# A change to a kernel

A Trainium2 kernel in raw Bass. Each change is traced through the code before it is run; then its result is given, and at the end why.

## The inputs

From the reference program:

~~~python
kernel_name = 'mk_seq_preln_d1_jaxref_r8_355e80'
_drawn_inputs = setup_inputs
def setup_inputs(seed: int=0):
    np.random.seed(seed)
    _w = jnp.asarray
    def _L0_attn_setup():
        import jax, jax.numpy as jnp
        import numpy as np
        D_MODEL = 128
        N_HEADS = 16
        D_K = D_MODEL // N_HEADS
        IDX_HEADS = 4
        IDX_DIM = 64
        TOP_K = 64
        ROPE_BASE = 1250
        NEG_INF = -1e+30
        def _rope(x):
            b, s, h, d = x.shape
            inv_freq = 1.0 / ROPE_BASE ** (jnp.arange(0, d, 2, dtype=jnp.float32) / d)
            t = jnp.arange(s, dtype=jnp.float32)
            freqs = jnp.outer(t, inv_freq)
            cos = jnp.cos(freqs)[None, :, None, :]
            sin = jnp.sin(freqs)[None, :, None, :]
            x1, x2 = (x[..., ::2], x[..., 1::2])
            o1 = x1 * cos - x2 * sin
            o2 = x2 * cos + x1 * sin
            return jnp.stack([o1, o2], axis=-1).reshape(b, s, h, d).astype(x.dtype)
        key = jax.random.key(seed)
        ks = jax.random.split(key, 6)
        B, S, D = (2, 256, D_MODEL)
        sd = 1.0 / np.sqrt(D)
        return {'x': jax.random.normal(ks[0], (B, S, D), jnp.float32), 'qkv_w': jax.random.uniform(ks[1], (3 * D, D), jnp.float32, -sd, sd), 'wo_w': jax.random.uniform(ks[2], (D, D), jnp.float32, -sd, sd), 'iq_w': jax.random.uniform(ks[3], (IDX_HEADS * IDX_DIM, D), jnp.float32, -sd, sd), 'ik_w': jax.random.uniform(ks[4], (IDX_DIM, D), jnp.float32, -sd, sd), 'iw_w': jax.random.uniform(ks[5], (IDX_HEADS, D), jnp.float32, -sd, sd)}
    _L0_attn_in = _L0_attn_setup()
    def _L0_ffn_setup():
        import jax, jax.numpy as jnp
        import numpy as np
        N_EMBD = 128
        N_STATE = 512
        key = jax.random.key(seed)
        k_x, k_w1, k_b1, k_w2, k_b2 = jax.random.split(key, 5)
        x = jax.random.normal(k_x, (4, 256, N_EMBD), dtype=jnp.float32)
        w1 = jax.random.normal(k_w1, (N_EMBD, N_STATE), dtype=jnp.float32) * (1.0 / np.sqrt(N_EMBD))
        b1 = jax.random.normal(k_b1, (N_STATE,), dtype=jnp.float32) * 0.02
        w2 = jax.random.normal(k_w2, (N_STATE, N_EMBD), dtype=jnp.float32) * (1.0 / np.sqrt(N_STATE))
        b2 = jax.random.normal(k_b2, (N_EMBD,), dtype=jnp.float32) * 0.02
        return {'x': x, 'w1': w1, 'b1': b1, 'w2': w2, 'b2': b2}
    _L0_ffn_in = _L0_ffn_setup()
    _d = {'L0_attn_x': _L0_attn_in['x'], 'L0_attn_qkv_w': _L0_attn_in['qkv_w'], 'L0_attn_wo_w': _L0_attn_in['wo_w'], 'L0_attn_iq_w': _L0_attn_in['iq_w'], 'L0_attn_ik_w': _L0_attn_in['ik_w'], 'L0_attn_iw_w': _L0_attn_in['iw_w'], 'L0_ffn_w1': _L0_ffn_in['w1'], 'L0_ffn_b1': _L0_ffn_in['b1'], 'L0_ffn_w2': _L0_ffn_in['w2'], 'L0_ffn_b2': _L0_ffn_in['b2']}
    _x0 = _d['L0_attn_x']
    _d['L0_attn_x'] = jax.random.normal(jax.random.fold_in(jax.random.key(seed), 1), (4, 1024, 128), dtype=_x0.dtype)
    del _x0
    return _d
def setup_inputs(seed=0):
    import zlib
    import numpy as np
    out = dict(_drawn_inputs(seed))
    spreads = {}
    factors = {'L0_ffn_b1': 5.116, 'L0_ffn_b2': 3.331}
    for name, (base, spread) in spreads.items():
        noise = np.random.default_rng([zlib.crc32(name.encode()), seed]).standard_normal(out[name].shape)
        drawn = base * np.exp(spread * noise) if base else spread * noise
        out[name] = jnp.asarray(drawn.astype(out[name].dtype))
    for name, factor in factors.items():
        out[name] = (out[name] * factor).astype(out[name].dtype)
    return out
~~~

## The kernel

This version passes the check below. Parts that the changes do not touch are left out, as marked.

~~~python
from contextlib import ExitStack
import concourse.bass as bass
from concourse import mybir
F32 = mybir.dt.float32
BF16 = mybir.dt.bfloat16
ALU = mybir.AluOpType
ACT = mybir.ActivationFunctionType
AX = mybir.AxisListType
P = 128
BANK = 512
B, S, D = 4, 1024, 128
HEADS, DK = 16, 8
IH, ID = 4, 64
TOPK = 64
STATE = 512
HG, HL = 4, 4
TILES = S // P
GROUPS = S // BANK
PARTS = 3
KROWS = PARTS * PARTS * DK
KC = KROWS + PARTS
# ... lines 22 to 28 left out
STEPS = [(hg, g, j) for hg in range(HG) for g in range(GROUPS) for j in range(4 * g + 4)]
CHUNKS = [(i, c, min(BANK, P * (i + 1) - c), h)
          for i in range(TILES) for c in range(0, P * (i + 1), BANK) for h in range(IH)]
NSTEP, NCHUNK, NPAIR = len(STEPS), len(CHUNKS), 2 * len(STEPS)
assert NSTEP == NCHUNK == 48
NGRP = HG * GROUPS
HALF_CHUNKS = 16
GROUP_END = [k for k in range(NSTEP) if k + 1 == NSTEP or STEPS[k + 1][:2] != STEPS[k][:2]]
def span(k):
    _, g, j = STEPS[k]
    t0 = max(P * j, BANK * g)
    return t0, BANK * (g + 1) - t0
# ... lines 41 to 47 stand in the diff
COST_SUM = sum(PAIR_COST)
def windows(first, last):
    return [first + (last - first) * sum(PAIR_COST[:p]) / COST_SUM for p in range(PAIRS + 1)]
def chunk_times(start, lead):
    times = []
    for c, (i, _, _, _) in enumerate(CHUNKS):
        p = i // 2
        mine = [x for x, ch in enumerate(CHUNKS) if ch[0] // 2 == p]
# ... lines 56 to 61 stand in the diff
    start = windows(0.0, 0.93)
    chunks_at = [[] for _ in range(NSTEP)]
    for c, aim in enumerate(chunk_times(start, 0.02)):
        if aim >= 0.0:
# ... lines 66 to 72 stand in the diff
        events.setdefault((p, min(ROUNDS, r)), []).append((what, n))
    return chunks_at, events
SLOTS = 4
FIRST = 2
def plan_first():
    slots = SLOTS * (GROUPS * B - FIRST)
    start = windows(0.10, 0.85)
    chunks_at = [[] for _ in range(slots)]
    for c, aim in enumerate(chunk_times(start, 0.0)):
# ... lines 82 to 88 left out
CHUNKS_AT, EVENTS = plan_batch()
FIRST_CHUNKS, FIRST_ROUNDS = plan_first()
QK_DMAS = 3 + 5
INDEX_DMAS = 6 + 4
class Chain:
    def __init__(self, eng, sem):
        self.eng, self.sem, self.count = eng, sem, 0
# ... lines 96 to 98 left out
    def wait(self, behind=0):
        if self.count > behind:
            self.eng.wait_ge(self.sem, self.count - behind)
# ... lines 102 to 104 left out
    def step(self):
        self.count += 1
        self.eng.sem_inc(self.sem, 1)
        self.wait()
    def restart(self):
        self.count = 0
        self.eng.sem_clear(self.sem)
class Selection:
    def __init__(self, nc, ctx, iw_all):
        def sb(name, shape, dt):
            return ctx.enter_context(nc.sbuf_tensor(name, shape, dt))
        def sem(name):
            return ctx.enter_context(nc.semaphore(name))
# ... lines 118 to 125 left out
        self.hidden = sb("hidden", [P, TILES, S], BF16)
        self.dots_ps = ctx.enter_context(nc.psum_tensor("dots_ps", [P, 2, BANK], F32))
        self.s_iqk = [sem(f"index_operands_loaded{r}") for r in range(2)]
        self.s_dots = sem("dots_ready")
        self.s_relu = sem("relu_ready")
        self.s_relu_used = sem("relu_used")
        self.s_index = sem("index_ready")
        self.s_sel = sem("selected")
    def load(self, sp, t, b):
        for half in range(2):
            n = BANK * (half + 1)
            for combo, pair in enumerate(((0, 0), (1, 1), (0, 2))):
                for lo, part in enumerate(pair):
                    src = t["iq_parts"][b, part, :, :, BANK * half:BANK * (half + 1)]
                    sp.dma_start(self.iq_op[ID * lo:ID * lo + ID, half, combo],
                                 src.rearrange("h d t -> d h t")).then_inc(self.s_iqk[half], 16)
# ... lines 142 to 145 left out
    def dots(self, pe, n, c):
        i, c0, wd, h = CHUNKS[c]
        half = i // 4
        if c == 0:
            pe.wait_ge(self.s_iqk[0], 16 * INDEX_DMAS * n + 16 * INDEX_DMAS)
        if c == HALF_CHUNKS:
            pe.wait_ge(self.s_iqk[1], 16 * INDEX_DMAS * n + 16 * INDEX_DMAS)
        if c >= 2 or not isinstance(n, int):
            pe.wait_ge(self.s_relu, NCHUNK * n + c - 1)
        qc = slice(P * (i % 4), P * (i % 4) + P)
        for m, kc in enumerate((0, 0, 1)):
            last = self.nc.tensor.matmul(self.dots_ps[:, c % 2, 0:wd], self.iq_op[:, half, m, h, qc],
                                         self.ik_op[:, half, kc, c0:c0 + wd], start=(m == 0), stop=(m == 2))
        last.then_inc(self.s_dots, 1)
    def keep_positive(self, act, n, c):
        i, c0, wd, h = CHUNKS[c]
        act.wait_ge(self.s_dots, NCHUNK * n + c + 1)
        if c >= 4 or not isinstance(n, int):
            act.wait_ge(self.s_relu_used, NCHUNK * n + c - 3)
        self.nc.scalar.activation(self.relu[:, c % 4, 0:wd], self.dots_ps[:, c % 2, 0:wd],
                                  ACT.Relu).then_inc(self.s_relu, 1)
# ... lines 167 to 169 left out
    def combine(self, pool, chain, n, c):
        nc = self.nc
        i, c0, wd, h = CHUNKS[c]
        dst = self.index[:, i % RING, c0:c0 + wd]
        weight = self.iw_cur[:, i, h:h + 1]
        if h == 0 and c0 == 0 and (i >= RING or not isinstance(n, int)):
            pool.wait_ge(self.s_sel, TILES * n + i - RING + 1)
        pool.wait_ge(self.s_relu, NCHUNK * n + c + 1)
# ... lines 178 to 181 left out
        else:
            chain.link(nc.gpsimd.tensor_scalar(r, r, weight, 0.0, ALU.mult, ALU.add))
            pool.wait_ge(self.s_relu_used, NCHUNK * n + c)
# ... lines 185 to 222 left out
def project_and_select_first(nc, t, ident, identb, sel, v_all, iw_all, q_op, k_op, bound, s_init, s_qk):
    with ExitStack() as ctx:
        def sb(name, shape, dt):
            return ctx.enter_context(nc.sbuf_tensor(name, shape, dt))
# ... lines 227 to 422 left out
            def turned(n):
                if n >= 2:
                    act.wait_ge(s_mm, NPROD * (n - 1))
                act.wait_ge(s_t, n + 1)
                nc.scalar.copy(xT[:, n % 2], ps[:, 0]).then_inc(s_xT, 1)
# ... lines 428 to 475 left out
        def _(pool):
# ... lines 477 to 499 left out
            nc.gpsimd.memset(q_op[64:KC, 1], 0.0).then_inc(s_init, 1)
# ... lines 501 to 524 left out
        def _(pe):
# ... lines 526 to 529 left out
            def turn(n):
# ... lines 531 to 533 left out
                for j in range(NT):
                    last = nc.tensor.transpose(ps[:, 0, P * j:P * (j + 1)], xn[:, j], ident[:])
                last.then_inc(s_t, 1)
# ... lines 537 to 542 left out
            for n in range(NA):
# ... lines 544 to 559 left out
                for e in range(2):
                    for j in range(2):
                        tile = 2 * e + j
                        last = nc.tensor.matmul(ps[:, 1 + e, (P + IH) * j:(P + IH) * (j + 1)],
                                                xT[:, n % 2, P * tile:P * (tile + 1)],
                                                w[:, COL["v"]:COL["v"] + P + IH], start=True, stop=True)
                    last.then_inc(s_mm, 1)
                pe.wait_ge(s_rc, 2 * n + 2)
                pe.wait_ge(s_sq, 2 * n + 2)
                for m in range(2 * NT):
                    last = nc.tensor.matmul(ps[:, 3, HEADS * m:HEADS * (m + 1)],
                                            squares[:, m // NT, P * (m % NT):P * (m % NT + 1)], head_of[:],
                                            start=True, stop=True)
                last.then_inc(s_nm, 1)
# ... lines 574 to 581 left out
            for a in range(2):
                last = nc.tensor.transpose(ps[0:HEADS, 1, P * a:P * (a + 1)], peak2[:, a], ident[:])
            last.then_inc(s_pt, 1)
            pe.wait_ge(s_pk, 2)
            nc.tensor.matmul(ps[0:1, 2, 0:HEADS], peak_product[:], ident[0:HEADS, 0:HEADS], start=True,
                             stop=True).then_inc(s_hb, 1)
def attend_all(nc, t, ident, identb, sel, v_all, q_op, k_op, bound, s_qk, ffn):
    with ExitStack() as ctx:
        def sb(name, shape, dt):
# ... lines 591 to 596 stand in the diff
        probs = sb("probs", [P, PB, HL, BANK], F32)
# ... lines 598 to 613 stand in the diff
        s_hid = [sem("hidden_t_even_ready"), sem("hidden_t_odd_ready")]
        s_v = sem("values_placed")
        s_sc = sem("logits_ready")
        s_p = sem("probs_ready")
        s_pv = sem("pv_done")
        s_mask = sem("weights_masked")
        s_oc = sem("out_copied")
        s_ot = sem("out_turned")
        s_norm = sem("normalised")
        s_ms = sem("max_logits_ready")
        s_mt = sem("max_taken")
        s_mtop = sem("maxima_ready")
        s_mturn = sem("maxima_turned")
        s_neg = sem("neg_parts_ready")
        s_cl = sem("max_rows_loaded")
        s_st = sem("rows_stored")
        s_chv = sem("vector_chain")
        s_chp = sem("pool_chain")
# ... lines 632 to 658 stand in the diff
                    if hg == 2 and index:
                        next_index(b + 2)
            with sp.Fori(0, B - 2) as b:
                batch(b, True, True)
            batch(B - 2, True, False)
            ffn.load_weights(sp, t)
            sp.wait_ge(s_st, 16)
            for half in range(2):
                ffn.load_rows(sp, t, 0, half)
            batch(B - 1, False, False)
# ... lines 669 to 693 stand in the diff
                        nc.tensor.matmul(bank, q_op[0:KROWS, r, hl, P * i:P * (i + 1)],
                                         k_op[0:KROWS, r, hl, c0:c0 + wd], start=True, stop=False,
                                         skip_group_check=True)
                        for j in range(c0 // P, (c0 + wd) // P):
                            last = nc.tensor.matmul(bank[:, P * j - c0:P * j - c0 + P],
                                                    hidden_t[:, j, P * i:P * (i + 1)], identb[:],
# ... lines 700 to 712 stand in the diff
                    for e in range(2):
                        if 2 * p + e < hidden_heads:
                            nc.tensor.matmul(pair[:, e, 0:wd], identb[:], hidden_t[:, j, t0:t0 + wd],
                                             start=True, stop=False)
                    for e in range(2):
                        last = nc.tensor.matmul(pair[:, e, 0:wd], k_op[:, r, 2 * p + e, P * j:P * (j + 1)],
                                                q_op[:, r, 2 * p + e, t0:t0 + wd],
                                                start=(2 * p + e >= hidden_heads), stop=True)
                    last.then_inc(s_sc, 1)
            def weigh(b, k, masked=False):
                hg, g, j = STEPS[k]
                t0, wd = span(k)
                n = GROUPS * hg + g
                if k == 0:
                    pe.wait_ge(s_v, b + 1)
                if j == 0 and not (isinstance(b, int) and b == 0 and n == 0):
# ... lines 729 to 797 stand in the diff
                last_batch(B - 1, False)
        @block.scalar
        def _(act):
            def exponents(b, k, banks=2):
                t0, wd = span(k)
                act.wait_ge(s_pv, NSTEP * b + max(k - PB + 1, 0))
                for p in range(2):
                    act.wait_ge(s_sc, NPAIR * b + 2 * k + p + 1)
                    nc.scalar.activation(probs[:, k % PB, 2 * p:2 * p + 2, 0:wd],
                                         pair_banks[(2 * k + p) % banks][:, :, 0:wd],
                                         ACT.Exp, scale=LOGIT_SCALE).then_inc(s_p, 1)
            def copy_out(b, n):
# ... lines 810 to 842 stand in the diff
        def _(pool):
            chain = Chain(pool, s_chp)
            chain.link(nc.gpsimd.memset(v_op[:, :, :, DK:VW], 0.0))
            nc.gpsimd.memset(v_op[:, :, :, DK:DK + 1], 1.0).then_inc(s_fill, 1)
            pool.wait_ge(s_fill, 1)
            def place_values(b):
                pool.wait_ge(s_pv, NSTEP * b)
                nc.gpsimd.tensor_copy(v_op[:, :, :, 0:DK],
                                      v_all[:, bass.ds(TILES * b, TILES), :].rearrange("p j (h d) -> p j h d", h=HEADS)
                                      ).then_inc(s_v, 1)
            def store(b):
                pool.wait_ge(s_norm, NGRP * b + NGRP)
                pool.dma_start(t["rows"][b], rows_out[:]).then_inc(s_st, 16)
            with pool.Fori(0, B - 1) as b:
                place_values(b)
                sel.begin_combine(chain, b + 1)
                for c in range(NCHUNK):
                    sel.combine(pool, chain, b + 1, c)
                store(b)
            place_values(B - 1)
            store(B - 1)
        @block.vector
        def _(dve):
# ... lines 866 to 894 stand in the diff
                exact_chain.link(nc.vector.tensor_copy(neg_parts[:, 1], neg[:, 1]))
                nc.vector.tensor_tensor(neg_parts[:, 2], neg[:, 1], neg_parts[:, 1],
                                        ALU.subtract).then_inc(s_neg, 1)
            def normalise(b, n):
                hg, g = n // GROUPS, n % GROUPS
                dve.wait_ge(s_ot, NGRP * b + n + 1)
                if n == 0 and not (isinstance(b, int) and b == 0):
                    dve.wait_ge(s_st, 16 * b)
                src = ps_t[:].rearrange("p (c h v) -> p c h v", c=4, h=HL)
                chain.link(nc.vector.reciprocal(recip[:], src[:, :, :, DK]))
# ... lines 905 to 943 stand in the diff
FFN_DMAS = 5
class FinishInputs:
    def __init__(self, nc, ctx):
        def sb(name, shape):
            return ctx.enter_context(nc.sbuf_tensor(name, shape, F32))
# ... lines 949 to 958 left out
    def load_rows(self, sp, t, b, half):
        rows = t["rows"][b, :, self.NT * half:self.NT * (half + 1)]
        sp.dma_start(self.orow[:, half], rows).then_inc(self.s_x[half], 16)
        sp.dma_start(self.xs[:, half], t["x"][b, half]).then_inc(self.s_x[half], 16)
    def load_weights(self, sp, t):
        for dst, name in ((self.wo, "wo"), (self.w1, "w1"), (self.b1, "b1"), (self.w2, "w2"), (self.b2, "b2")):
            sp.dma_start(dst[:], t[name]).then_inc(self.s_w, 16)
def finish_all(nc, t, ident, ffn):
    with ExitStack() as ctx:
        def sb(name, shape, dt):
            return ctx.enter_context(nc.sbuf_tensor(name, shape, dt))
        def sem(name):
            return ctx.enter_context(nc.semaphore(name))
# ... lines 972 to 985 left out
        ps = ctx.enter_context(nc.psum_tensor("psf", [P, 8, BANK], F32))
# ... lines 987 to 989 left out
        s_x2 = sem("x2_ready")
# ... lines 991 to 998 left out
        s_y = sem("ffn_products")
        s_res = sem("result_ready")
        s_st = sem("result_stored")
        s_ch = sem("vector_chain_f")
# ... lines 1003 to 1019 stand in the diff
            def turn_attn(b, half):
                n = 2 * b + half
                pe.wait_ge(s_x[half], 32 * b + 32)
                pe.wait_ge(s_oT, n)
                for j in range(NT):
                    last = nc.tensor.transpose(ps[:, 0, P * j:P * (j + 1)], orow[:, half, j], ident[:])
                last.then_inc(s_ot, 1)
            def project(n):
                pe.wait_ge(s_x2, n)
                pe.wait_ge(s_oT, n + 1)
                for j in range(NT):
                    last = nc.tensor.matmul(ps[:, 1, P * j:P * (j + 1)], oT[:, P * j:P * (j + 1)], wo[:],
                                            start=True, stop=True)
                last.then_inc(s_pr, 1)
            def turn_xn(n):
                pe.wait_ge(s_xT, n)
                pe.wait_ge(s_xn, n + 1)
                for j in range(NT):
                    last = nc.tensor.transpose(ps[:, 2, P * j:P * (j + 1)], xn[:, j], ident[:])
                last.then_inc(s_t, 1)
            def batch(b, more):
                for half in range(2):
                    n = 2 * b + half
                    pe.wait_ge(s_g, NH * n)
                    pe.wait_ge(s_xT, n + 1)
# ... lines 1045 to 1056 stand in the diff
                        for m in range(NH):
# ... lines 1058 to 1063 stand in the diff
                project(half)
            turn_xn(0)
            with pe.Fori(0, B - 1) as b:
                batch(b, True)
            batch(B - 1, False)
        @block.scalar
        def _(act):
            def copy_attn(n):
                act.wait_ge(s_pr, n)
                act.wait_ge(s_ot, n + 1)
                nc.scalar.copy(oT[:], ps[:, 0]).then_inc(s_oT, 1)
            def copy_xn(n):
                act.wait_ge(s_h, NH * n)
                act.wait_ge(s_t, n + 1)
                nc.scalar.copy(xT[:], ps[:, 2]).then_inc(s_xT, 1)
            def batch(b, more):
                for half in range(2):
                    n = 2 * b + half
                    act.wait_ge(s_y, n)
# ... lines 1083 to 1090 stand in the diff
            copy_attn(0)
            copy_attn(1)
            copy_xn(0)
            with act.Fori(0, B - 1) as b:
                batch(b, True)
            batch(B - 1, False)
# ... lines 1097 to 1105 left out
        def _(dve):
            chain = Chain(dve, s_ch)
            def residual_and_norm(b, half):
# ... lines 1109 to 1113 left out
                nc.vector.tensor_tensor(x2[:, half].rearrange("p j d -> p (j d)"), ps[:, 1],
                                        xs[:, half].rearrange("p j d -> p (j d)"), ALU.add).then_inc(s_x2, 1)
                dve.wait_ge(s_x2, n + 1)
# ... lines 1117 to 1125 left out
                for j in range(NT):
                    last = nc.vector.tensor_scalar(xn[:, j], x2[:, half, j], mv[:, j, 0:1], rstd[:, j:j + 1],
                                                   ALU.subtract, ALU.mult)
                last.then_inc(s_xn, 1)
# ... lines 1130 to 1132 left out
            def batch(b, more):
                chain.restart()
                for half in range(2):
                    n = 2 * b + half
                    dve.wait_ge(s_y, n + 1)
                    dve.wait_ge(s_st, 32 * b)
                    nc.vector.tensor_tensor(res[:, half].rearrange("p j d -> p (j d)"), ps[:, 7],
                                            x2[:, half].rearrange("p j d -> p (j d)"), ALU.add).then_inc(s_res, 1)
                    if more:
                        residual_and_norm(b + 1, half)
# ... lines 1143 to 1148 left out
def build(nc, t):
    with ExitStack() as ctx:
        ident = ctx.enter_context(nc.sbuf_tensor("ident", [P, P], F32))
        ffn = FinishInputs(nc, ctx)
        with ExitStack() as inner:
            def sb(name, shape, dt):
                return inner.enter_context(nc.sbuf_tensor(name, shape, dt))
            identb = sb("identb", [P, P], BF16)
            v_all = sb("v_all", [P, B * TILES, P], F32)
            iw_all = sb("iw_all", [P, B * TILES, IH], F32)
            q_op = sb("q_op", [KC, 2, HL, S], BF16)
# ... lines 1160 to 1163 left out
            s_qk = [inner.enter_context(nc.semaphore(f"qk_loaded{r}")) for r in range(2)]
            sel = Selection(nc, inner, iw_all)
# ... lines 1166 to 1168 left out
def kernel(**inputs):
# ... lines 1170 to 1208 left out
    t["iq_parts"] = nc.dram_tensor("iq_parts", (B, PARTS, IH, ID, S), BF16, kind="Internal").ap()
    for name in ("q", "k", "ik"):
        rows = ID if name == "ik" else P
        t[name + "_parts"] = nc.dram_tensor(name + "_parts", (B, PARTS, rows, S), BF16, kind="Internal").ap()
# ... lines 1213 to 1218 left out
~~~

## The check

Each version is built for the chip and then run in the instruction-level simulator with its race detector on. The run must end, and the outputs must be finite and agree with the reference within bounds. A version can fail by a data race, a semaphore race, a deadlock, NaN or inf, wrong values, a read of memory that it has not written, or a refusal by the build. The simulator fills memory that was never written with NaN and refuses most reads of bytes that still belong to an earlier tile. The race detector takes semaphore waits and drains, with what follows from them, as order. Queue order serves between TensorE's matmuls and transposes, except in the row-tile case below; on another engine it does not order a compute instruction's write after an earlier compute instruction's read, whatever the distance. It also counts as data races, when nothing orders them, two engines on one PSUM bank and 32-partition quadrant, reads included; two matmuls from different row tiles of one tiling mode into one bank and quadrant; and two Pool instructions in which different Q7 cores both read or both write the same 16 partitions, the cores being counted from each operand's start partition. A wait on an engine's compute instruction covers its earlier compute instructions. Most reads of SBUF or PSUM bytes last written under another tensor's name are refused, padding included.

## Change 1, to the kernel above

~~~diff
--- before.py
+++ after.py
@@ -41,7 +41,7 @@
 ROUNDS = TOPK // 8
 PAIRS = TILES // 2
 PB = 3
-MASKED = slice(1, HL)
+UNMASKED = 1
 RING = 4
 EARLY = 2 * IH
 PAIR_COST = [2 * (2 * p + 1) + 3.0 for p in range(PAIRS)]
@@ -56,6 +56,13 @@
         share = (c - mine[0]) / len(mine)
         times.append(max(0.0, start[p - 1] - lead + (start[p] - start[p - 1]) * 0.85 * share) if p else -1.0)
     return times
+NTURN = 6
+NEXT_TURNS = {41: 0, 43: 1}
+TURNS = {0: (2, 3), 1: (4, 5)}
+EARLY_AT = {0: range(0, 3), 1: range(3, 6), 2: range(6, EARLY)}
+def turned_blocks(v):
+    g = int(v >= 2)
+    return [(j, max(4 * g, j), 4 * g + 4) for j in (2 * v - 4 * g, 2 * v - 4 * g + 1)]
 def plan_batch():
     wide = [span(k)[1] for k in range(NSTEP)]
     done = [sum(wide[:k + 1]) / sum(wide) for k in range(NSTEP)]
@@ -66,7 +73,8 @@
             chunks_at[next(k for k in range(NSTEP) if done[k] >= aim)].append(c)
     events = {}
     todo = [(done[k + 1] if k + 1 < NSTEP else 2.0, "norm", n) for n, k in enumerate(GROUP_END)]
-    todo += [(done[(NSTEP // HG) * hg - 2] if hg else -1.0, "max", hg) for hg in range(HG)]
+    todo += [(done[GROUP_END[n - 1] - 1] if n else -1.0, "max", n) for n in range(NGRP)]
+    todo += [(done[k], "turn", v) for k, v in NEXT_TURNS.items() if v == 0]
     for when, what, n in sorted(todo):
         p = max([x for x in range(PAIRS) if start[x] <= when], default=0)
         r = int(ROUNDS * max(when - start[p], 0) / (start[p + 1] - start[p]))
@@ -591,6 +599,8 @@
             return ctx.enter_context(nc.sbuf_tensor(name, shape, dt))
         def sem(name):
             return ctx.enter_context(nc.semaphore(name))
+        NMAX = (TILES // GROUPS) * HL
+        NCL = 16 * PARTS * HL
         v_op = sb("v_op", [P, TILES, HEADS, VW], F32)
         hidden = sel.hidden
         hidden_t = sb("hidden_t", [P, TILES, S], BF16)
@@ -598,16 +608,22 @@
         out_t = sb("out_t", [P, 2, BANK], F32)
         recip = sb("recip", [P, 4, HL], F32)
         rows_out = sb("rows_out", [P, TILES, D], F32)
-        top = sb("top", [P, TILES * HL], F32)
-        neg = sb("neg", [TILES * HL, 3, P], F32)
-        neg_parts = sb("neg_parts", [TILES * HL, PARTS, P], BF16)
+        top = sb("top", [P, NMAX], F32)
+        neg = sb("neg", [NMAX, 3, P], F32)
+        neg_parts = sb("neg_parts", [NMAX, PARTS, P], BF16)
         ps_s = ctx.enter_context(nc.psum_tensor("ps_s", [P, 4, BANK], F32))
         ps_o = ctx.enter_context(nc.psum_tensor("ps_o", [P, BANK], F32))
         ps_d = sel.dots_ps
         ps_t = ctx.enter_context(nc.psum_tensor("ps_t", [P, BANK], F32))
         pair_banks = [ps_s[:, 0:2], ps_s[:, 2:4], ps_d[:, 0:2]]
-        turn_banks = [ps_t[:].bitcast(BF16), ps_d[:, 0].bitcast(BF16),
-                      ps_s[:, 2].bitcast(BF16), ps_s[:, 3].bitcast(BF16)]
+        turn_bank = ps_t[:].bitcast(BF16)
+        def turned(v):
+            at = 0
+            for j, lo, hi in turned_blocks(v):
+                yield hidden_t[:, j, P * lo:P * hi], turn_bank[:, at:at + P * (hi - lo)]
+                at += P * (hi - lo)
+        def wait_turned(eng, b, v):
+            eng.wait_ge(s_hid[v % 2], NTURN // 2 * b + v // 2 + 1)
         s_relu, s_sel = sel.s_relu, sel.s_sel
         s_fill = sem("value_operand_filled")
         s_turned = sem("selection_turned")
@@ -632,27 +648,29 @@
         s_cht = sem("selection_chain")
         s_chm = sem("maxima_chain")
         block = ctx.enter_context(nc.Block())
-        NMAX = TILES * HL
         @block.sync
         def _(sp):
-            def load_maxima(b, hg):
-                sp.wait_ge(s_neg, HG * b + hg + 1)
-                sp.wait_ge(s_cl, 32)
+            def load_maxima(b, hg, g):
+                sp.wait_ge(s_neg, NGRP * b + GROUPS * hg + g + 1)
                 for p in range(PARTS):
-                    dst = q_op[KROWS + p:KROWS + p + 1, hg % 2].rearrange("o h (i t) -> o (h i) t", i=TILES)
-                    sp.dma_start(dst, neg_parts[:, p, :]).then_inc(s_cl, 16)
+                    for hl in range(HL):
+                        dst = q_op[KROWS + p:KROWS + p + 1, hg % 2, hl, BANK * g:BANK * (g + 1)]
+                        sp.dma_start(dst.rearrange("o (i t) -> o i t", i=TILES // GROUPS),
+                                     neg_parts[4 * hl:4 * hl + 4, p, :]).then_inc(s_cl, 16)
             src = bound["row"][:].rearrange("o (n t) -> o n t", n=1).broadcast_to([1, HL * S // BANK, BANK])
             for r in range(2):
                 sp.dma_start(q_op[KROWS:KROWS + 1, r].rearrange("o h (n t) -> o (h n) t", t=BANK), src)\
                   .then_inc(s_cl, 16)
             exact = sp.value_load(bound["exact"][0:1, 0:1], min_val=0, max_val=1)
+            sp.wait_ge(s_cl, 32)
             def next_index(b):
                 sp.wait_ge(sel.s_dots, NCHUNK * b)
                 sel.load(sp, t, b)
             def batch(b, more, index):
                 for hg in range(HG):
                     with sp.If(exact > 0):
-                        load_maxima(b, hg)
+                        for g in range(GROUPS):
+                            load_maxima(b, hg, g)
                     if hg + 2 < HG or more:
                         sp.wait_ge(s_sc, NPAIR * b + (NPAIR // HG) * (hg + 1))
                         load_head_group(sp, t, q_op, k_op, s_qk, b + (hg + 2) // HG, (hg + 2) % HG)
@@ -669,25 +687,30 @@
             sp.wait_ge(s_st, 16 * B)
         @block.tensor
         def _(pe):
-            def turn_selection(b, more):
-                pe.wait_ge(s_relu, NCHUNK * b + NCHUNK + (EARLY if more else 0))
-                pe.wait_ge(s_p, NPAIR * b)
-                pe.wait_ge(s_norm, NGRP * b)
-                pe.wait_ge(s_sel, TILES * b + TILES)
-                for j in range(TILES):
-                    if j >= 4:
-                        pe.wait_ge(s_hid[j % 2], TILES // 2 * b + (j - 4) // 2 + 1)
-                    for i in range(j, TILES):
-                        last = nc.tensor.transpose(turn_banks[j % 4][:, P * (i - j):P * (i - j + 1)],
-                                                   hidden[:, i, P * j:P * (j + 1)], identb[:])
-                    last.then_inc(s_turned, 1)
-            def row_maxima(b, hg):
+            def turn_selection(b, v, normalised):
+                pe.wait_ge(s_sel, TILES * b + (TILES // 2 if v < 2 else TILES))
+                pe.wait_ge(s_norm, normalised)
+                if v:
+                    wait_turned(pe, b, v - 1)
+                else:
+                    pe.wait_ge(s_hid[1], NTURN // 2 * b)
+                at = 0
+                for j, lo, hi in turned_blocks(v):
+                    for i in range(lo, hi):
+                        last = nc.tensor.transpose(turn_bank[:, at:at + P], hidden[:, i, P * j:P * (j + 1)], identb[:])
+                        at += P
+                last.then_inc(s_turned, 1)
+            def row_maxima(b, hg, g):
                 r = hg % 2
-                pe.wait_ge(s_p, NPAIR * b + (NPAIR // HG) * hg)
+                n = GROUPS * hg + g
+                first = NMAX * (NGRP * b + n)
+                pe.wait_ge(s_p, NPAIR * b + 2 * (GROUP_END[n - 1] + 1 if n else 0))
+                wait_turned(pe, b, 4 if g else 0)
+                wait_turned(pe, b, 5 if g else 1)
                 for m in range(NMAX):
-                    i, hl = m // HL, m % HL
+                    i, hl = 4 * g + m // HL, m % HL
                     if m >= 2:
-                        pe.wait_ge(s_mt, NMAX * (HG * b + hg) + m - 1)
+                        pe.wait_ge(s_mt, first + m - 1)
                     for c0 in range(0, P * (i + 1), BANK):
                         wd = min(BANK, P * (i + 1) - c0)
                         bank = ps_s[:, 2 * (m % 2) + c0 // BANK, 0:wd]
@@ -700,13 +723,15 @@
                                                     start=False, stop=(P * (j + 1) == c0 + wd),
                                                     skip_group_check=True)
                     last.then_inc(s_ms, 1)
-                pe.wait_ge(s_mtop, HG * b + hg + 1)
+                pe.wait_ge(s_mtop, NGRP * b + n + 1)
                 nc.tensor.transpose(ps_s[0:NMAX, 0, 0:P], top[:], ident[:]).then_inc(s_mturn, 1)
-                pe.wait_ge(s_cl, 32 + 16 * PARTS * (HG * b + hg + 1))
+                pe.wait_ge(s_cl, 32 + NCL * (NGRP * b + n + 1))
             def logits(b, k, hidden_heads=HL, banks=2):
                 hg, g, j = STEPS[k]
                 r = hg % 2
                 t0, wd = span(k)
+                if hg == 0:
+                    wait_turned(pe, b, 2 * g + j // 2)
                 for p in range(2):
                     pair = pair_banks[(2 * k + p) % banks]
                     pe.wait_ge(s_p, NPAIR * b + max(2 * k + p + 1 - banks, 0))
@@ -729,69 +754,79 @@
                     pe.wait_ge(s_oc, NGRP * b + n)
                 pe.wait_ge(s_p, NPAIR * b + 2 * k + 2)
                 if masked:
-                    pe.wait_ge(s_mask, k + 1)
+                    pe.wait_ge(s_mask, 2 * k + 2)
                 for hl in range(HL):
                     last = nc.tensor.matmul(ps_o[VW * hl:VW * (hl + 1), t0 - BANK * g:BANK],
                                             v_op[:, j, HL * hg + hl, :], probs[:, k % PB, hl, 0:wd],
                                             start=(j == 0), stop=(k in GROUP_END))
                 last.then_inc(s_pv, 1)
-            def turn_out(b, n):
+            def turn_out(b, n, more=False):
                 pe.wait_ge(s_oc, NGRP * b + n + 1)
                 if n:
                     pe.wait_ge(s_norm, NGRP * b + n)
+                if n == 0:
+                    wait_turned(pe, b, NTURN - 1)
+                if n == NGRP - 1 and more:
+                    wait_turned(pe, b + 1, 1)
                 for c in range(4):
                     last = nc.tensor.transpose(ps_t[:, P * c:P * (c + 1)], out_t[:, n % 2, P * c:P * (c + 1)],
                                                ident[:])
                 last.then_inc(s_ot, 1)
+            def load_done(b, hg):
+                pe.wait_ge(s_qk[hg % 2], 16 * QK_DMAS * (2 * b + hg // 2 + 1))
             def begin(b, k):
                 hg, g, j = STEPS[k]
-                if g == 0 and j == 0:
-                    pe.wait_ge(s_qk[hg % 2], 16 * QK_DMAS * (2 * b + hg // 2 + 1))
+                if j == 0:
+                    load_done(b, hg)
                     with pe.If(exact > 0):
-                        row_maxima(b, hg)
+                        row_maxima(b, hg, g)
                 logits(b, k)
-            def batch(b, more):
-                if more:
-                    for c in range(EARLY):
-                        sel.dots(pe, b + 1, c)
-                turn_selection(b, more)
-                for half in range(2):
-                    pe.wait_ge(s_hid[half], TILES // 2 * b + TILES // 2)
+            def batch(b):
                 begin(b, 0)
                 for k in range(NSTEP):
                     if k + 1 < NSTEP:
                         begin(b, k + 1)
+                    if k in TURNS:
+                        turn_selection(b, TURNS[k][0], NGRP * b)
                     weigh(b, k)
+                    if k in TURNS:
+                        turn_selection(b, TURNS[k][1], NGRP * b)
                     if k - 1 in GROUP_END:
                         turn_out(b, GROUP_END.index(k - 1))
-                    if more:
-                        for c in CHUNKS_AT[k]:
-                            sel.dots(pe, b + 1, c)
-                turn_out(b, NGRP - 1)
+                    for c in EARLY_AT.get(k, []):
+                        sel.dots(pe, b + 1, c)
+                    for c in CHUNKS_AT[k]:
+                        sel.dots(pe, b + 1, c)
+                    if k in NEXT_TURNS:
+                        turn_selection(b + 1, NEXT_TURNS[k], NGRP * b + NGRP - 1)
+                turn_out(b, NGRP - 1, True)
             def last_batch(b, exact_maxima):
                 def begin_last(k):
                     hg, g, j = STEPS[k]
-                    if g == 0 and j == 0:
-                        pe.wait_ge(s_qk[hg % 2], 16 * QK_DMAS * (2 * b + hg // 2 + 1))
+                    if j == 0:
+                        load_done(b, hg)
                         if exact_maxima:
-                            row_maxima(b, hg)
-                    logits(b, k, HL if exact_maxima else MASKED.start, banks=3)
+                            row_maxima(b, hg, g)
+                    logits(b, k, HL if exact_maxima else UNMASKED, banks=3)
                 begin_last(0)
                 begin_last(1)
                 for k in range(NSTEP):
                     if k + 2 < NSTEP:
                         begin_last(k + 2)
+                    if k in TURNS:
+                        turn_selection(b, TURNS[k][0], NGRP * b)
                     weigh(b, k, masked=True)
+                    if k in TURNS:
+                        turn_selection(b, TURNS[k][1], NGRP * b)
                     if k - 1 in GROUP_END:
                         turn_out(b, GROUP_END.index(k - 1))
                 turn_out(b, NGRP - 1)
             pe.wait_ge(s_cl, 32)
             exact = pe.value_load(bound["exact"][0:1, 0:1], min_val=0, max_val=1)
+            for v in range(2):
+                turn_selection(0, v, 0)
             with pe.Fori(0, B - 1) as b:
-                batch(b, True)
-            turn_selection(B - 1, False)
-            for half in range(2):
-                pe.wait_ge(s_hid[half], TILES // 2 * B)
+                batch(b)
             with pe.If(exact > 0):
                 last_batch(B - 1, True)
             with pe.If(exact < 1):
@@ -810,33 +845,36 @@
                 act.wait_ge(s_pv, NSTEP * b + GROUP_END[n] + 1)
                 act.wait_ge(s_ot, NGRP * b + max(n - 1, 0))
                 nc.scalar.copy(out_t[:, n % 2], ps_o[:]).then_inc(s_oc, 1)
-            def take_turned(b):
-                for j in range(1, TILES, 2):
-                    act.wait_ge(s_turned, TILES * b + j + 1)
-                    act.wait_ge(s_sc, NPAIR * b)
-                    nc.scalar.copy(hidden_t[:, j, P * j:S], turn_banks[j % 4][:, 0:S - P * j]).then_inc(s_hid[1], 1)
-            def batch(b, more):
-                if more:
-                    for c in range(EARLY):
-                        sel.keep_positive(act, b + 1, c)
-                take_turned(b)
+            def take_turned(b, v):
+                act.wait_ge(s_turned, NTURN * b + v + 1)
+                for dst, src in turned(v):
+                    last = nc.scalar.copy(dst, src)
+                last.then_inc(s_hid[1], 1)
+            def batch(b):
                 exponents(b, 0)
                 for k in range(NSTEP):
                     if k + 1 < NSTEP:
                         exponents(b, k + 1)
+                    if k in TURNS:
+                        take_turned(b, TURNS[k][1])
                     if k in GROUP_END:
                         copy_out(b, GROUP_END.index(k))
-                    if more:
-                        for c in CHUNKS_AT[k]:
-                            sel.keep_positive(act, b + 1, c)
+                    for c in EARLY_AT.get(k, []):
+                        sel.keep_positive(act, b + 1, c)
+                    for c in CHUNKS_AT[k]:
+                        sel.keep_positive(act, b + 1, c)
+                    if NEXT_TURNS.get(k) == 1:
+                        take_turned(b + 1, 1)
+            take_turned(0, 1)
             with act.Fori(0, B - 1) as b:
-                batch(b, True)
-            take_turned(B - 1)
+                batch(b)
             exponents(B - 1, 0, 3)
             exponents(B - 1, 1, 3)
             for k in range(NSTEP):
                 if k + 2 < NSTEP:
                     exponents(B - 1, k + 2, 3)
+                if k in TURNS:
+                    take_turned(B - 1, TURNS[k][1])
                 if k in GROUP_END:
                     copy_out(B - 1, GROUP_END.index(k))
         @block.gpsimd
@@ -866,29 +904,24 @@
             chain = Chain(dve, s_chv)
             picks = Chain(dve, s_cht)
             exact_chain = Chain(dve, s_chm)
-            def take_turned(b):
-                for j in range(0, TILES, 2):
-                    dve.wait_ge(s_turned, TILES * b + j + 1)
-                    dve.wait_ge(s_sc, NPAIR * b)
-                    nc.vector.tensor_copy(hidden_t[:, j, P * j:S],
-                                          turn_banks[j % 4][:, 0:S - P * j]).then_inc(s_hid[0], 1)
-            def maxima(b, hg):
+            def take_turned(b, v):
+                dve.wait_ge(s_turned, NTURN * b + v + 1)
+                for dst, src in turned(v):
+                    last = nc.vector.tensor_copy(dst, src)
+                last.then_inc(s_hid[0], 1)
+            def maxima(b, n):
                 exact_chain.restart()
                 for m in range(NMAX):
-                    i = m // HL
-                    dve.wait_ge(s_ms, NMAX * (HG * b + hg) + m + 1)
-                    if P * (i + 1) <= BANK:
-                        src, axis = ps_s[:, 2 * (m % 2), 0:P * (i + 1)], AX.X
-                    else:
-                        src = ps_s[:].rearrange("p c t -> p (c t)")[:, 2 * BANK * (m % 2):2 * BANK * (m % 2) + P * (i + 1)]
-                        axis = AX.X
-                    last = nc.vector.tensor_reduce(top[:, TILES * (m % HL) + i:TILES * (m % HL) + i + 1], src, axis, ALU.max)
-                    last.then_inc(s_mt, 1)
-                dve.wait_ge(s_mt, NMAX * (HG * b + hg + 1))
+                    i, hl = 4 * (n % GROUPS) + m // HL, m % HL
+                    dve.wait_ge(s_ms, NMAX * (NGRP * b + n) + m + 1)
+                    src = ps_s[:, 2 * (m % 2):2 * (m % 2) + 2].rearrange("p c t -> p (c t)")[:, 0:P * (i + 1)]
+                    nc.vector.tensor_reduce(top[:, 4 * hl + i % 4:4 * hl + i % 4 + 1], src, AX.X,
+                                            ALU.max).then_inc(s_mt, 1)
+                dve.wait_ge(s_mt, NMAX * (NGRP * b + n + 1))
                 dve.sem_inc(s_mtop, 1)
-                dve.wait_ge(s_mturn, HG * b + hg + 1)
-                if not (isinstance(b, int) and b == 0 and hg == 0):
-                    dve.wait_ge(s_cl, 32 + 16 * PARTS * (HG * b + hg))
+                dve.wait_ge(s_mturn, NGRP * b + n + 1)
+                if n or not isinstance(b, int):
+                    dve.wait_ge(s_cl, 32 + NCL * (NGRP * b + n))
                 exact_chain.link(nc.vector.tensor_scalar(neg[:, 0], ps_s[0:NMAX, 0, 0:P], -1.0, None, ALU.mult))
                 exact_chain.link(nc.vector.tensor_copy(neg_parts[:, 0], neg[:, 0]))
                 exact_chain.link(nc.vector.tensor_tensor(neg[:, 1], neg[:, 0], neg_parts[:, 0], ALU.subtract))
@@ -905,39 +938,46 @@
                 dst = rows_out[:, 4 * g:4 * g + 4, 32 * hg:32 * hg + 32].rearrange("p c (h d) -> p c h d", h=HL)
                 rb = recip[:].rearrange("p c (h o) -> p c h o", o=1).broadcast_to([P, 4, HL, DK])
                 nc.vector.tensor_tensor(dst, src[:, :, :, 0:DK], rb, ALU.mult).then_inc(s_norm, 1)
-            def batch(b, more):
+            def batch(b):
                 chain.restart()
                 picks.restart()
-                take_turned(b)
                 for p in range(PAIRS):
                     for r in range(ROUNDS + 1):
                         for what, n in EVENTS.get((p, r), []):
                             if what == "norm":
                                 normalise(b, n)
+                            elif what == "turn":
+                                take_turned(b + 1, n)
                             else:
                                 with dve.If(exact > 0):
                                     maxima(b, n)
-                        if more and r < ROUNDS:
+                                if n == 0:
+                                    for v in range(2, NTURN, 2):
+                                        take_turned(b, v)
+                        if r < ROUNDS:
                             sel.select(dve, picks, b + 1, p, r)
             def mask(b, k):
                 hg, g, j = STEPS[k]
                 t0, wd = span(k)
-                heads = HL - MASKED.start
-                dve.wait_ge(s_p, NPAIR * b + 2 * k + 2)
-                w = probs[:, k % PB, MASKED, 0:wd]
-                bias = hidden_t[:, j, t0:t0 + wd].rearrange("p (o t) -> p o t", o=1).broadcast_to([P, heads, wd])
-                nc.vector.scalar_tensor_tensor(w, bias, -1.0, w, ALU.is_ge, ALU.mult).then_inc(s_mask, 1)
+                for p, heads in ((1, slice(UNMASKED, 2)), (2, slice(2, HL))):
+                    dve.wait_ge(s_p, NPAIR * b + 2 * k + p)
+                    w = probs[:, k % PB, heads, 0:wd]
+                    bias = hidden_t[:, j, t0:t0 + wd].rearrange("p (o t) -> p o t", o=1)
+                    nc.vector.scalar_tensor_tensor(w, bias.broadcast_to([P, heads.stop - heads.start, wd]), -1.0, w,
+                                                   ALU.is_ge, ALU.mult).then_inc(s_mask, 1)
             exact = dve.value_load(bound["exact"][0:1, 0:1], min_val=0, max_val=1)
+            take_turned(0, 0)
             with dve.Fori(0, B - 1) as b:
-                batch(b, True)
+                batch(b)
             chain.restart()
-            take_turned(B - 1)
-            dve.wait_ge(s_hid[1], TILES // 2 * B)
             for k in range(NSTEP):
-                if k % (NSTEP // HG) == 0:
+                hg, g, j = STEPS[k]
+                if j == 0:
                     with dve.If(exact > 0):
-                        maxima(B - 1, k // (NSTEP // HG))
+                        maxima(B - 1, GROUPS * hg + g)
                 mask(B - 1, k)
+                if k in TURNS:
+                    take_turned(B - 1, TURNS[k][0])
                 if k - 2 in GROUP_END:
                     normalise(B - 1, GROUP_END.index(k - 2))
             normalise(B - 1, NGRP - 1)
@@ -1003,17 +1043,20 @@
         block = ctx.enter_context(nc.Block())
         @block.sync
         def _(sp):
-            def batch(b, more):
+            def batch(b, loads):
                 for half in range(2):
                     n = 2 * b + half
-                    if more:
-                        sp.wait_ge(s_x2, n + 1)
-                        ffn.load_rows(sp, t, b + 1, half)
+                    if half < loads:
+                        sp.wait_ge(s_x2, n + 2)
+                        ffn.load_rows(sp, t, b + 1 + half, 1 - half)
                     sp.wait_ge(s_res, n + 1)
                     sp.dma_start(t["out"][b, half], res[:, half]).then_inc(s_st, 16)
-            with sp.Fori(0, B - 1) as b:
-                batch(b, True)
-            batch(B - 1, False)
+            sp.wait_ge(s_x2, 1)
+            ffn.load_rows(sp, t, 1, 0)
+            with sp.Fori(0, B - 2) as b:
+                batch(b, 2)
+            batch(B - 2, 1)
+            batch(B - 1, 0)
             sp.wait_ge(s_st, 16 * 2 * B)
         @block.tensor
         def _(pe):
@@ -1045,12 +1088,8 @@
                     for m in range(NH):
                         nc.tensor.matmul(ps[:, 3 + m], w1[:, P * m:P * (m + 1)], xT[:], start=True,
                                          stop=True).then_inc(s_h, 1)
-                        if m == 1 and more:
-                            turn_attn(b + 1, half)
-                    if half == 0 or more:
-                        turn_xn(n + 1)
                     if more:
-                        project(n + 2)
+                        turn_attn(b + 1, half)
                     pe.wait_ge(s_res, n)
                     pe.wait_ge(s_g, NH * n + NH)
                     for j in range(NT):
@@ -1058,6 +1097,10 @@
                             last = nc.tensor.matmul(ps[:, 7, P * j:P * (j + 1)], h[:, m, P * j:P * (j + 1)],
                                                     w2[:, m], start=(m == 0), stop=(m == NH - 1))
                     last.then_inc(s_y, 1)
+                    if half == 0 or more:
+                        turn_xn(n + 1)
+                    if more:
+                        project(n + 2)
             pe.wait_ge(s_w, 16 * FFN_DMAS)
             for half in range(2):
                 turn_attn(0, half)
@@ -1083,8 +1126,8 @@
                     for m in range(NH):
                         act.wait_ge(s_h, NH * n + m + 1)
                         nc.scalar.activation(h[:, m], ps[:, 3 + m], ACT.Gelu, bias=b1[:, m:m + 1]).then_inc(s_g, 1)
-                        if m == 1 and more:
-                            copy_attn(n + 2)
+                    if more:
+                        copy_attn(n + 2)
                     if half == 0 or more:
                         copy_xn(n + 1)
             act.wait_ge(s_w, 16 * FFN_DMAS)
~~~

### Trace

1. The diff, hunk by hunk.
- `MASKED` becomes `UNMASKED = 1`.
- New tables: `NTURN`, `NEXT_TURNS`, `TURNS`, `EARLY_AT`, `turned_blocks`. Chunks 0..7 move from the batch start to steps 0..2.
- `plan_batch`: a "max" event per group (8) and one "turn" event.
- Buffers: `top`, `neg`, `neg_parts` shrink to 16 rows. Turned blocks all go through `ps_t`.
- SP: `load_maxima` per (hg, g), 12 DMAs each on `s_cl`.
- PE: `turn_selection(b, v)`, `row_maxima(b, hg, g)`, and new waits in `logits`, `turn_out` and `weigh` (`2 * k + 2`).
- ACT and DVE: `take_turned(b, v)`, per-group `maxima`, split `mask`.
- Finish phase: row loads are earlier; `turn_attn`, `turn_xn`, `project` and `copy_attn` move.

2. Geometry of the turns. `turned_blocks` gives v=0: j=0 cols 0:512 and j=1 cols 128:512. v=2 gives j=0,1 cols 512:1024, which is 8 blocks, or 1024 bf16: exactly one 2 KiB bank. v=4 gives 4+3 blocks and v=5 gives 2+1. All fit `ps_t`. The union over v is the upper triangle that `logits` reads.

3. Is `hidden_t` overwritten under a reader? v=0,1 of batch b+1 are turned at steps 41 and 43. Their columns 0:512 were last read by logits 36..39, earlier PE work. `take_turned` waits `NTURN * b + v + 1` on `s_turned`, incremented by a later PE transpose, and a wait on it covers earlier PE instructions. v=2..5 write columns 512 up, last read by logits 40..47 of the previous batch, also earlier on PE. Closed.

4. Is `ps_t` shared safely? `turn_selection(b + 1, 0, 8b+7)` waits for normalise 6. v=1 waits `s_hid[0]` for v=0. The last `turn_out` waits `wait_turned(b + 1, 1)`. In the next batch v=2 waits `s_norm` at 8(b+1). `turn_out(b, 0)` waits for v=5, whose transposes waited for v=4. Each tenant of the bank is drained before the next. Closed.

5. The old `turn_selection` waited for `s_relu` up to `NCHUNK * b + NCHUNK`. Does the last batch now write `ps_d` under a relu read? Its first use is pair 2 (k=1, p=0), after `s_p >= 288`. That count comes from ACT's exponents of step 47, issued after every `keep_positive` of the loop. Closed.

6. Chunk order needs numbers. Both PE and ACT run, in step k, `for c in EARLY_AT.get(k, [])` and then `for c in CHUNKS_AT[k]`. `EARLY_AT` is 0: 0,1,2; 1: 3,4,5; 2: 6,7. Which chunks are in `CHUNKS_AT[0]`?
- Costs are 5, 9, 13, 17, sum 44, so `start` from `windows(0.0, 0.93)` is 0, 0.1057, 0.2959, 0.5707, 0.93.
- Pair 0 (i=0,1) holds chunks 0..7 with aim -1, skipped by `if aim >= 0.0`. Pair 1 (i=2,3) holds chunks 8..15.
- Their aims are `max(0.0, 0 - 0.02 + 0.1057 * 0.85 * share)`, share 0, 1/8, ...: 0, 0, 0.0025, 0.0137, 0.0249, 0.0362, 0.0474, 0.0586.
- Widths: a head group is 1280 + 3328 = 4608 columns, four make 18432. `done[0]` = 512/18432 = 0.0278, `done[1]` = 896/18432 = 0.0486, `done[2]` = 1152/18432 = 0.0625.
- So `CHUNKS_AT[0]` = 8..12, `CHUNKS_AT[1]` = 13,14, and `CHUNKS_AT[2]` begins with 15.

7. The issue order on PE and ACT is therefore 0,1,2,8,9,10,11,12 in step 0, then 3,4,5,13,14, then 6,7,15. Do the counts tolerate this? The waits are by chunk index: `pe.wait_ge(self.s_relu, NCHUNK * n + c - 1)` and `act.wait_ge(self.s_dots, NCHUNK * n + c + 1)`, and each chunk adds one to each semaphore. Before the change all of 0..7 ran before step 0, so position equalled index.

8. First loop trip, b=0, n=1. `s_relu` and `s_dots` both stand at 48 on entry: the passing counts put batch 0's 48 chunks before this loop.
- PE runs `begin(0)`, `begin(1)`, turn v=2, `weigh(0)`, turn v=3, then dots 0, 1, 2. The waits for `s_relu` are 47, 48, 49; ACT supplies 49 with relu 0. `s_dots` ends at 51.
- ACT runs exponents 0 and 1, takes v=3, then relus chunks 0, 1, 2. Its `s_dots` waits 49, 50, 51 pass. `s_relu` ends at 51.
- PE meets `dots(pe, 1, 8)`: the wait is `s_relu >= 48 + 7 = 55`, the value is 51.
- ACT meets `keep_positive(act, 1, 8)`: the wait is `s_dots >= 48 + 9 = 57`, the value is 51.

9. Can anything else supply the missing counts? `s_dots` is raised by `dots` on PE, and `s_relu` by `keep_positive` on ACT. Pool only waits on `s_relu` in the printed part of `combine`, at `NCHUNK * n + c + 1`, which agrees with one increment per chunk. Pool can combine chunks 0..2 and then waits for 52. Chunks 3..7 sit behind the blocked waits on both queues. The runtime flag `exact` does not alter this path. PE and ACT wait on each other for ever.

10. Does the run reach that point? The pre-loop turns v=0,1 need `s_sel >= 4`, met by the first phase. DVE takes v=0 and ACT v=1. In the loop, DVE runs maxima 0 if `exact`, then takes v=2. It waits for v=4 at `s_turned` 5, which PE gives only in step 1, so DVE stalls too. PE's own step 0 turns need v=1 (ACT, done) and v=2 (DVE, taken). Nothing earlier blocks.

11. Remaining places, briefly.
- Maxima: `top[:, 4 * hl + i % 4]` matches `neg_parts[4 * hl:4 * hl + 4]`, and 12 DMAs × 16 = 192 = `NCL`. For b=3, n=0 DVE skips the `s_cl` wait, but PE waited for that count before the transpose behind `s_mturn`. Closed.
- `mask`: two increments per step match `2 * k + 2`. Its reads of `hidden_t` follow `s_p`, which follows `wait_turned` in `logits`. Closed.
- Finish: `load_rows(b + 1, 1)` waits x2 of (b,1), and (b+2, 0) waits x2 of (b+1, 0), the last reader of that slot. Closed.

12. Weighing. No build fault or earlier race appears in the printed lines. The step 0 order 0,1,2,8 against index-based waits (55 against 51, and 57 against 51) is certain on every schedule and met in the first loop trip. The forecast is a hang.

Verdict before the run: it deadlocks (chance of passing: 3 in 100).

### Result

The version deadlocked.

~~~text
DeadlockException: Deadlock detected!
simulate(): machine quiescent with 13 timeline(s) still parked — deadlock:
  Core 0: PE waits for ACT, ACT waits for PE.
  The program has branches, so an instruction said to be still to come may never run.
  Core 0: PE is stuck at I-3253 (Matmult, kernel.py:165): relu_ready (Sem109) is 51 and must be >= 55. ACT I-8301 (Activation, kernel.py:173) adds 1 on each pass of its loop, and ACT is stuck in that loop at I-8320; 47 more instructions would add to it.
  Core 0: ACT is stuck at I-8320 (RegisterAlu, just before kernel.py:173): dots_ready (Sem108) is 51 and must be >= 57. PE I-3239 (Matmult, kernel.py:165) adds 1 on each pass of its loop, and PE is stuck in that loop at I-3253; 47 more instructions would add to it.
  Core 0: DVE is stuck at I-10012 (TensorCopy, kernel.py:910): selection_turned (Sem145) is 4 and must be >= 5. PE I-3204 (Matmult, kernel.py:700) adds 1 on each pass of its loop, and PE is stuck in tha
~~~

## Trying a fix

Step 6 found the order and step 8 the counts: PE waits for `relu_ready` 55 at chunk 8 and ACT for `dots_ready` 57, both at 51. DVE's stuck `selection_turned` follows, its text cut. `plan_batch` must place no chunk before the last `EARLY_AT` step; both engines share that plan.

~~~diff
--- before.py
+++ after.py
@@ -71,5 +71,5 @@
     for c, aim in enumerate(chunk_times(start, 0.02)):
         if aim >= 0.0:
-            chunks_at[next(k for k in range(NSTEP) if done[k] >= aim)].append(c)
+            chunks_at[next(k for k in range(max(EARLY_AT), NSTEP) if done[k] >= aim)].append(c)
     events = {}
     todo = [(done[k + 1] if k + 1 < NSTEP else 2.0, "norm", n) for n, k in enumerate(GROUP_END)]
~~~

Steps 0 and 1 now hold only chunks 0..5; step 2 runs 6, 7, then 8..15, and chunk 16 stays at step 4. PE, ACT and Pool thus share one ascending order. Tiles 2 and 3 need only selections of the previous batch, so the eight chunks packed into step 2 should drain before the maxima of step 4. No memory is added. The risk is a race in the moved turns or finish phase that the deadlock hid. Chance of passing: 77 in 100.

The patched version passed the check.

The pass confirms that one ascending order on PE and ACT removes the deadlock. It does not separately prove the moved turns or the earlier row loads of the finish phase, and the patched version was not run on a chip. The patch cures the fault: `EARLY_AT` keeps its steps. It gives up planned chunks in steps 0 and 1, so step 2 issues ten, 6..15.

## Why change 1 failed

The deciding rule comes from the code: waits computed from the chunk index need issue in index order, on both queues. Before the change all `EARLY` chunks ran ahead of step 0, so no entry of `CHUNKS_AT` could overtake them.

By the code's own counts both waits are unsatisfiable, so a chip would hang too (not run).

The trace in hindsight. The forecast was right. Steps 6 to 8 decided it, with the recomputed placement and then the counts, which are the message's values. Step 10's DVE stall at `s_turned` 5 is confirmed as well. Step 1 is wrong on one shape: `neg` and `neg_parts` shrink to 16 rows, but `top`, `[P, NMAX]`, keeps its 128 rows and shrinks to 16 columns. The verdict does not rest on it.

Step 8's entry value of 48 rested on the first phase, which is largely left out; the reported value after three chunks confirms it. The closings of steps 3 to 5 and 11 are not tested by the deadlocked run. The patched version kept those lines and passed, which supports them in the simulator only, and, where they stand under a test of `exact`, only if the run took that branch.

To carry over. When part of an ordered work list is delayed into steps that a second schedule also fills, list the merged issue order for the first steps and compare each index-based semaphore wait with the increments issued before it.
